# A change to a kernel

A Trainium2 kernel in Tile. Each change is traced through the code before it is run; then its result is given, and at the end why.

## The inputs

From the reference program:

~~~python
kernel_name = 'mk_perceiver_d1_seqx_r8_d5b9d4'
~~~

The reference program's inputs, by name, type and shape:

~~~text
x: float32 [16, 64, 256]
ctx_2048: float32 [16, 1601, 256]
L0_xattn_ln_w: float32 [256]
L0_xattn_ln_b: float32 [256]
L0_xattn_wq: float32 [2048, 256]
L0_xattn_wq_scale: float32 []
L0_xattn_q_in_scale: float32 [256]
L0_xattn_wqx: float32 [2048, 256]
L0_xattn_wqx_scale: float32 []
L0_xattn_qx_in_scale: float32 [256]
L0_xattn_wk: float32 [1024, 256]
L0_xattn_wk_scale: float32 []
L0_xattn_k_in_scale: float32 [256]
L0_xattn_wv: float32 [1024, 256]
L0_xattn_wv_scale: float32 []
L0_xattn_v_in_scale: float32 [256]
L0_xattn_w_kv_x: float32 [2048, 256]
L0_xattn_qln_w: float32 [128]
L0_xattn_qln_b: float32 [128]
L0_xattn_kln_w: float32 [128]
L0_xattn_kln_b: float32 [128]
L0_xattn_qxln_w: float32 [128]
L0_xattn_qxln_b: float32 [128]
L0_xattn_kxln_w: float32 [128]
L0_xattn_kxln_b: float32 [128]
L0_xattn_wproj: float32 [256, 4096]
L0_xattn_proj_w_scale: float32 []
L0_xattn_proj_in_scale: float32 []
L0_xattn_proj_smooth: float32 [4096]
L0_attn_attn_norm_w: float32 [256]
L0_attn_ffn_norm_w: float32 [256]
L0_attn_qkv_w: float32 [768, 256]
L0_attn_o_w: float32 [256, 256]
L0_attn_ffn_up_w: float32 [1024, 256]
L0_attn_ffn_down_w: float32 [256, 512]
L0_ffn_gate_w: float32 [704, 256]
L0_ffn_up_w: float32 [704, 256]
L0_ffn_down_w: float32 [256, 704]
L0_ffn_gate_s: float32 [704]
L0_ffn_up_s: float32 [704]
L0_ffn_down_s: float32 [256]
~~~

## The kernel

This version passes the check below.

~~~python
import heapq
import itertools
import math
from contextlib import ExitStack
import numpy as np
import concourse.bacc as bacc
import concourse.bass as bass
import concourse.tile as tile
from concourse import bass_isa, mybir
from concourse.bass_utils import run_bass_kernel_spmd
from concourse.masks import make_identity
F32 = mybir.dt.float32
F32R = mybir.dt.float32r
BF16 = mybir.dt.bfloat16
U16 = mybir.dt.uint16
AF = mybir.ActivationFunctionType
ALU = mybir.AluOpType
AX = mybir.AxisListType
PSUM = bass.MemoryType.PSUM
P = 128
B, S, H = 16, 64, 256
T = 1601
NH, G, D = 16, 8, 128
NT = B * S // P
NP = 4
NC = (T + P - 1) // P
TAIL = T - (NC - 1) * P
EPS = 1e-5
FP8_MAX = 448.0
INTER = 704
CHUNKS = [(0, 128), (128, 128), (256, 128), (384, 128), (512, 96), (608, 96)]
C_ATT = 1.0 / math.sqrt(D)
ROUND = 1.5 * 2.0**23
MASKED = -1e30
SCHEDULE = {
    0: (-9, [4, 11, 18, 25], [-1, 1, 14, 21]),
    1: (26, [36, 47, 58, 71], [40, 51, 62, 74]),
}
_COLS = {}
_N = 0
for _name, _w in [
    ("ln_w", 2), ("ln_b", 2), ("s_q", 2), ("s_k", 2), ("s_v", 2), ("s_qx", 2), ("smooth", 32),
    ("qln_w", 1), ("qln_b", 1), ("kln_w", 1), ("kln_b", 1), ("qxln_w", 1), ("qxln_b", 1), ("kxln_w", 1), ("kxln_b", 1),
    ("gate_s", 6), ("up_s", 6), ("wq_s", 1), ("wk_s", 1), ("wv_s", 1), ("wqx_s", 1), ("p_in", 1), ("p_w", 1),
]:
    _COLS[_name] = slice(_N, _N + _w)
    _N += _w
NCOL = _N
def body(tc, ctx, a):
    nc = tc.nc
    V, A, PE, GP = nc.vector, nc.scalar, nc.tensor, nc.gpsimd
    const = ctx.enter_context(tc.tile_pool(name="const", bufs=1))
    small = ctx.enter_context(tc.tile_pool(name="small", bufs=8))
    wp = ctx.enter_context(tc.tile_pool(name="wp", bufs=7))
    ctxp = ctx.enter_context(tc.tile_pool(name="ctxp", bufs=4))
    kp = ctx.enter_context(tc.tile_pool(name="kp", bufs=2))
    pp = ctx.enter_context(tc.tile_pool(name="pp", bufs=5))
    qp = ctx.enter_context(tc.tile_pool(name="qp", bufs=2))
    one = ctx.enter_context(tc.tile_pool(name="one", bufs=1))
    dram = ctx.enter_context(tc.tile_pool(name="dram", bufs=2, space=bass.MemoryType.DRAM))
    ps_mm = ctx.enter_context(tc.tile_pool(name="ps_mm", bufs=2, space=PSUM))
    ps_tr = ctx.enter_context(tc.tile_pool(name="ps_tr", bufs=2, space=PSUM))
    ps_s = ctx.enter_context(tc.tile_pool(name="ps_s", bufs=2, space=PSUM))
    ps_acc = ctx.enter_context(tc.tile_pool(name="ps_acc", bufs=1, space=PSUM))
    def tr_tile(name, dt=F32):
        return ps_tr.tile([P, 512], dt, tag="tr", name=name)
    def s_tile(name):
        return ps_s.tile([P, 512], F32, tag="s", name=name)
    heap, count = [], itertools.count()
    def spawn(step, rank, gen):
        heapq.heappush(heap, (step, rank, next(count), gen))
    def at(step, rank, fn):
        def once():
            fn()
            yield 1
        spawn(step, rank, once())
    def run():
        while heap:
            step, rank, _, gen = heapq.heappop(heap)
            wait = next(gen, None)
            if wait is not None:
                heapq.heappush(heap, (step + wait, rank, next(count), gen))
    xs_in = a["x"].rearrange("(i p) h -> i p h", p=P)
    xr = [const.tile([P, H], F32, tag=f"x{i}", name=f"x{i}") for i in range(NT)]
    nc.scalar.dma_start(out=xr[0], in_=xs_in[0])
    vec = const.tile([P, NCOL], F32, tag="vec", name="vec")
    nc.scalar.dma_start(out=vec, in_=a["vec"])
    w_kvT = a["w_kv_x"].rearrange("(k p) o -> p k o", p=P)
    wkx = const.tile([P, 2, 1024], F32, tag="wkx", name="wkx")
    def col(name, j=0):
        s = _COLS[name].start + j
        return vec[:, s : s + 1]
    ident = const.tile([P, P], F32, tag="ident", name="ident")
    make_identity(nc, ident)
    identb = const.tile([P, P], BF16, tag="identb", name="identb")
    V.tensor_copy(identb, ident)
    nhalf = const.tile([P, 8], F32, tag="nhalf", name="nhalf")
    GP.memset(nhalf, -0.5)
    rsc = const.tile([P, 40], F32, tag="rsc", name="rsc")
    s0 = _COLS["s_q"].start
    V.reciprocal(rsc, vec[:, s0 : s0 + 40])
    w0 = _COLS["wq_s"].start
    wsq = const.tile([P, 4], F32, tag="wsq", name="wsq")
    V.tensor_tensor(wsq, vec[:, w0 : w0 + 4], vec[:, w0 : w0 + 4], ALU.mult)
    pscale = const.tile([P, 1], F32, tag="pscale", name="pscale")
    V.tensor_tensor(pscale, col("p_in"), col("p_w"), ALU.mult)
    rows = const.tile([P, 3, H], F32, tag="rows", name="rows")
    shp = const.tile([P, 32 + 8 + P], F32, tag="shp", name="shp")
    rope, hmask, cmask = shp[:, 0:32], shp[:, 32:40], shp[:, 40 : 40 + P]
    tern = dram.tile([P, 3072], BF16, tag="tern", name="tern", bufs=1)
    wmean = const.tile([P, 3], F32, tag="wmean", name="wmean")
    def more_constants():
        for i in range(1, NT):
            nc.sync.dma_start(out=xr[i], in_=xs_in[i])
        nc.sync.dma_start(out=rows, in_=a["rows"].partition_broadcast(P))
        nc.sync.dma_start(out=shp, in_=a["shapes"])
    def rsqrt(out, in_, scale, g):
        n = in_.shape[0]
        ve = small.tile([P, 8], F32, tag="ve", name="ve")
        if scale is None:
            GP.tensor_scalar(ve[:n, :g], in_, EPS, None, ALU.add)
        else:
            GP.tensor_scalar(ve[:n, :g], in_, scale, EPS, ALU.mult, ALU.add)
        GP.tensor_tensor(out, ve[:n, :g], nhalf[:n, :g], ALU.pow)
    def norm_stats(src, g, w, scale=None, scale_sq=None):
        st = small.tile([P, 4, 6], F32, tag="st", name="st")
        mv = small.tile([P, 4, 2], F32, tag="mv", name="mv")
        rs = small.tile([P, 4], F32, tag="rs", name="rs")
        for j in range(g):
            V.bn_stats(st[:, j, :], src[:, j * w : (j + 1) * w])
            V.bn_aggr(mv[:, j, :], st[:, j, :])
        rsqrt(rs[:, :g], mv[:, :g, 1], None if scale is None else scale_sq, g)
        if scale is not None:
            GP.tensor_scalar(rs[:, :g], rs[:, :g], scale, None, ALU.mult)
        return mv, rs
    def norm_apply(out, src, stats, g, w):
        mv, rs = stats
        for j in range(g):
            V.tensor_scalar(
                out[:, j * w : (j + 1) * w], src[:, j * w : (j + 1) * w],
                mv[:, j, 0:1], rs[:, j : j + 1], ALU.subtract, ALU.mult,
            )
    def quant_tile():
        return qp.tile([P, 512], F32, tag="q_y", name="q_y")
    def fp8_round(y, emit):
        n = y.shape[1]
        yb = qp.tile([P, 512], BF16, tag="q_yb", name="q_yb")[:, :n]
        V.tensor_scalar(yb, y, FP8_MAX, -FP8_MAX, ALU.min, ALU.max)
        e = qp.tile([P, 512], U16, tag="q_e", name="q_e", bufs=1)[:, :n]
        V.tensor_single_scalar(e, yb.bitcast(U16), 0x7F80, ALU.bitwise_and)
        m = qp.tile([P, 512], BF16, tag="q_m", name="q_m", bufs=1)[:, :n]
        V.tensor_scalar(m, e.bitcast(BF16), 2.0**-6, 1.5 * 2.0**20, ALU.max, ALU.mult)
        V.tensor_tensor(y, yb, m, ALU.add)
        emit(y, m)
    def piece(name, *parts):
        t = wp.tile([P, 1024], F32, tag="w", name=name)
        for view, src in parts:
            nc.sync.dma_start(out=view(t), in_=src)
        return t
    def cols_of(name, o, n):
        return a[name].rearrange("(k p) o -> p k o", p=P)[:, :, o : o + n]
    def v2(t):
        return t.rearrange("p (k o) -> p k o", k=2)
    def raw_piece(kind, p):
        if kind in ("wq", "wqx"):
            return piece(kind, (v2, cols_of(kind, 512 * p, 512)))
        if kind == "wkv":
            return piece(
                kind, (lambda t: v2(t)[:, :, 0:256], cols_of("wk", 256 * p, 256)),
                (lambda t: v2(t)[:, :, 256:512], cols_of("wv", 256 * p, 256)),
            )
        return piece(
            "wproj",
            (lambda t: t.rearrange("p (f o) -> p f o", f=4),
             a["wproj"][512 * p : 512 * (p + 1), :].rearrange("(f p) o -> p f o", p=P)),
        )
    halves = {}
    def split(kind, p):
        raw = raw_piece(kind, p)
        yield 2
        cols = {"wq": [("s_q", 0, 512)], "wqx": [("s_qx", 0, 512)], "wkv": [("s_k", 0, 256), ("s_v", 256, 256)]}
        for name, o, n in cols.get(kind, []):
            for k in range(2):
                w = v2(raw)[:, k, o : o + n]
                V.tensor_scalar(w, w, col(name, k), None, ALU.mult)
        hi = wp.tile([P, 1024], F32R, tag="w", name="w_hi")
        A.copy(hi, raw)
        lo = wp.tile([P, 1024], F32R, tag="w", name="w_lo")
        V.tensor_tensor(lo, raw, hi.bitcast(F32), ALU.subtract)
        yield 1
        d = [dram.tile([P, 1024], F32, tag=f"{kind}{p}{e}", name=f"{kind}_{e}", bufs=1) for e in range(2)]
        for e, t in enumerate((hi, lo)):
            nc.sync.dma_start(out=d[e], in_=t.bitcast(F32))
        halves[kind, p] = d
    def weights(kind, p):
        out = []
        for d in halves[kind, p]:
            t = wp.tile([P, 1024], F32R, tag="w", name=kind)
            nc.sync.dma_start(out=t.bitcast(F32), in_=d)
            out.append(t)
        return out
    def to_cat(y, exact):
        cat = qp.tile([P, 4, P], F32R if exact else F32, tag="cat", name="cat")
        def emit(t, m):
            for g in range(2):
                V.tensor_tensor(
                    cat[:, 2 * g : 2 * g + 2, :].rearrange("p h (b s) -> p b h s", b=2),
                    t[:, 256 * g : 256 * (g + 1)].rearrange("p (b h s) -> p b h s", b=2, h=2),
                    m[:, 256 * g : 256 * (g + 1)].rearrange("p (b h s) -> p b h s", b=2, h=2), ALU.subtract,
                )
        fp8_round(y, emit)
        return cat
    def project_out(i, cat, ws):
        po = s_tile("po_p")
        for h in range(4):
            for e, w in enumerate(ws):
                PE.matmul(
                    po[:, 0:H], lhsT=cat[:, h, :], rhs=w[:, h * H : (h + 1) * H],
                    start=h + e == 0, stop=h == 3 and e == len(ws) - 1,
                )
        V.scalar_tensor_tensor(xr[i], po[:, 0:H], pscale, xr[i], ALU.mult, ALU.add)
    xqs, qxs = {}, {}
    def ln_tile(i):
        st = norm_stats(xr[i], 1, H)
        yield 1
        hid = one.tile([P, H], F32, tag="hid", name="hid")
        norm_apply(hid, xr[i], st, 1, H)
        st = norm_stats(hid, 1, H)
        yield 1
        norm_apply(hid, hid, st, 1, H)
        yield 1
        tr = tr_tile("tr_x")
        for k in range(2):
            PE.transpose(tr[:, k * P : (k + 1) * P], hid[:, k * P : (k + 1) * P], ident)
        lnT = one.tile([P, 2, P], F32, tag="hid", name="lnT")
        for k in range(2):
            V.tensor_scalar(lnT[:, k, :], tr[:, k * P : (k + 1) * P], col("ln_w", k), col("ln_b", k), ALU.mult, ALU.add)
        xqs[i] = [None] * 4
        for v, name in [(3, "s_qx"), (0, "s_q"), (1, "s_k"), (2, "s_v")]:
            yield 1
            y = quant_tile()[:, 0:256]
            for k in range(2):
                V.tensor_scalar(
                    y[:, k * P : (k + 1) * P], lnT[:, k, :], rsc[:, 2 * v + k : 2 * v + k + 1], None, ALU.mult
                )
            xv = one.tile([P, 2, P], F32R if i else F32, tag=f"xq{v}", name=f"xq{v}")
            def emit(t, m, xv=xv, name=name):
                V.tensor_tensor(xv.rearrange("p k t -> p (k t)"), t, m, ALU.subtract)
                for k in range(0 if i else 2):
                    V.tensor_scalar(xv[:, k, :], xv[:, k, :], col(name, k), None, ALU.mult)
            fp8_round(y, emit)
            xqs[i][v] = xv
    def project(out, xq, ws, o, n):
        for k in range(2):
            for e, w in enumerate(ws):
                PE.matmul(
                    out, lhsT=xq[:, k, :], rhs=v2(w)[:, k, o : o + n],
                    start=k + e == 0, stop=k == 1 and e == len(ws) - 1,
                )
    def heads(xq, ws, scale, scale_sq, lw, lb, out_t):
        ps = s_tile("ps_q")
        project(ps, xq, ws, 0, 512)
        qn = qp.tile([P, 512], F32, tag="qn", name="qn")
        A.copy(qn, ps)
        yield 1
        st = norm_stats(qn, 4, D, scale=scale, scale_sq=scale_sq)
        yield 1
        norm_apply(qn, qn, st, 4, D)
        yield 1
        tr = tr_tile("tr_q")
        for h in range(4):
            PE.transpose(tr[:, h * P : (h + 1) * P], qn[:, h * P : (h + 1) * P], ident)
        A.activation(
            out_t().rearrange("p b h s -> p h b s"), tr.rearrange("p (h b s) -> p h b s", h=4, b=2),
            AF.Identity, bias=lb, scale=lw,
        )
    def queries(i, p):
        ws = weights("wqx", p) if i else [raw_piece("wqx", p)]
        yield 3
        if p % 2 == 0:
            qxs[i, p // 2] = qp.tile([P, 2, 8, S], F32, tag="qx", name="qx")
        out = qxs[i, p // 2]
        yield from heads(
            xqs[i][3], ws, col("wqx_s"), wsq[:, 3:4], col("qxln_w"), col("qxln_b"),
            lambda: out[:, :, 4 * (p % 2) : 4 * (p % 2) + 4, :],
        )
    def self_attention(i, p):
        st = {}
        w_q = weights("wq", p) if i else [raw_piece("wq", p)]
        yield 1
        w_kv = weights("wkv", p) if i else [raw_piece("wkv", p)]
        yield 2
        xq = xqs[i]
        def q_tile():
            st["qT"] = one.tile([P, 2, 4, S], F32, tag="qT", name="qT")
            return st["qT"]
        q = heads(xq[0], w_q, col("wq_s"), wsq[:, 0:1], col("qln_w"), col("qln_b"), q_tile)
        next(q)
        yield 1
        ps = s_tile("ps_kv")
        for v in range(2):
            project(ps[:, 256 * v : 256 * (v + 1)], xq[1 + v], w_kv, 256 * v, 256)
        kn = one.tile([P, 256], F32, tag="kn1", name="kn1")
        A.copy(kn, ps[:, 0:256])
        vs = one.tile([P, 256], F32, tag="vs1", name="vs1")
        A.activation(vs, ps[:, 256:512], AF.Copy, scale=col("wv_s"))
        next(q)
        yield 1
        next(q)
        stats = norm_stats(kn, 2, D, scale=col("wk_s"), scale_sq=wsq[:, 1:2])
        yield 1
        next(q, None)
        norm_apply(kn, kn, stats, 2, D)
        yield 1
        tr = tr_tile("tr_k")
        for g in range(2):
            PE.transpose(tr[:, g * P : (g + 1) * P], kn[:, g * P : (g + 1) * P], ident)
        kT = one.tile([P, 2, P], F32, tag="kT1", name="kT1")
        A.activation(
            kT, tr[:, 0:256].rearrange("p (g t) -> p g t", g=2), AF.Identity, bias=col("kln_b"), scale=col("kln_w")
        )
        yield 1
        sc = s_tile("sc1")
        qT = st["qT"]
        for g in range(2):
            for b in range(2):
                j = 2 * g + b
                PE.matmul(
                    sc[:, j * S : (j + 1) * S], lhsT=qT[:, b, 2 * g : 2 * g + 2, :].rearrange("p h s -> p (h s)"),
                    rhs=kT[:, g, b * S : (b + 1) * S], start=True, stop=True,
                )
        mx = small.tile([P, 4], F32, tag="mx", name="mx")
        V.reduce_max(mx, sc[:, 0:256].rearrange("p (j t) -> p j t", j=4), axis=AX.X)
        nb = small.tile([P, 4], F32, tag="nb", name="nb")
        V.tensor_scalar(nb, mx, -C_ATT, None, ALU.mult)
        pr = one.tile([P, 4, S], F32, tag="pr1", name="pr1")
        sm = small.tile([P, 4], F32, tag="sm", name="sm")
        for j in range(4):
            A.activation(
                pr[:, j, :], sc[:, j * S : (j + 1) * S], AF.Exp, bias=nb[:, j : j + 1], scale=C_ATT,
                accum_out=sm[:, j : j + 1],
            )
        yield 1
        rv = small.tile([P, 4], F32, tag="rv", name="rv")
        V.reciprocal(rv, sm)
        V.tensor_tensor(pr, pr, rv.unsqueeze(2).to_broadcast([P, 4, S]), ALU.mult)
        yield 1
        tr = tr_tile("tr_p")
        for g in range(2):
            PE.transpose(tr[:, g * P : (g + 1) * P], pr[:, 2 * g : 2 * g + 2, :].rearrange("p j t -> p (j t)"), ident)
        pT = one.tile([P, 2, P], F32, tag="pT1", name="pT1")
        V.tensor_copy(pT, tr[:, 0:256].rearrange("p (g q) -> p g q", g=2))
        w_p = weights("wproj", p) if i else [raw_piece("wproj", p)]
        yield 1
        y = quant_tile()
        y5 = y.rearrange("p (g b h s) -> p b g h s", g=2, b=2, h=2)
        po = [s_tile(f"po_s{b}") for b in range(2)]
        for g in range(2):
            for b in range(2):
                PE.matmul(
                    po[b][:, g * P : (g + 1) * P], lhsT=vs[b * S : (b + 1) * S, g * D : (g + 1) * D],
                    rhs=pT[b * S : (b + 1) * S, g, :], start=True, stop=True,
                )
        r4 = rsc[:, 8 + 4 * p : 12 + 4 * p].rearrange("p (g h) -> p g h", g=2)
        for b in range(2):
            V.tensor_tensor(
                y5[:, b], po[b][:, 0:256].rearrange("p (g h s) -> p g h s", g=2, h=2),
                r4.unsqueeze(3).to_broadcast([P, 2, 2, S]), ALU.mult,
            )
        cat = to_cat(y, i > 0)
        yield 2
        project_out(i, cat, w_p)
    def rows_of(c):
        return P if c < NC - 1 else TAIL
    pairs = {}
    def unit(i, hh, bb, base):
        b = 2 * i + bb
        st = {"cxT": {}, "cxN": {}, "ps": {}, "ss": {}, "rs": {}, "kn": {}, "kT": {}, "P": {}, "pT": {}}
        pair = pairs.setdefault((i, hh), {})
        def load_T(c):
            t0 = c * P
            n = min(256, T - t0)
            t = ctxp.tile([P, 2, 256], F32, tag="ctxT", name="ctxT")
            nc.sync.dma_start(out=t[:, :, :n], in_=a["ctx"][b].rearrange("(k p) t -> p k t", p=P)[:, :, t0 : t0 + n])
            st["cxT"][c // 2] = t
        def load_N(c):
            n = rows_of(c)
            t = ctxp.tile([P, H], F32, tag="ctxN", name="ctxN")
            nc.sync.dma_start(out=t[:n, :], in_=a["ctx_n"][b][c * P : c * P + n, :])
            st["cxN"][c] = t
        def project(c):
            n, o = rows_of(c), (c % 2) * P
            ps = ps_mm.tile([P, 512], F32, tag="mm", name="ps_k")
            for k in range(2):
                PE.matmul(
                    ps[:n, :], lhsT=st["cxT"][c // 2][:, k, o : o + n], rhs=wkx[:, k, 512 * hh : 512 * (hh + 1)],
                    start=k == 0, stop=k == 1,
                )
            sq = one.tile([P, 512], F32, tag="sq", name="sq")
            A.activation(sq[:n], ps[:n], AF.Square)
            st["ps"][c], st["ss"][c] = ps, sq
        def squares(c):
            n = rows_of(c)
            ss = small.tile([P, 4], F32, tag="ss", name="ss")
            V.reduce_sum(ss[:n], st["ss"].pop(c)[:n].rearrange("p (g d) -> p g d", g=4), axis=AX.X)
            rs = small.tile([P, 4], F32, tag="rsx", name="rsx")
            rsqrt(rs[:n], ss[:n], 1.0 / D, 4)
            st["rs"][c] = rs
        def normalise(c):
            n, ps, rs = rows_of(c), st["ps"].pop(c), st["rs"].pop(c)
            kn = one.tile([P, 512], F32, tag="kn", name="kn", bufs=2)
            V.tensor_tensor(
                kn[:n].rearrange("p (g d) -> p g d", g=4), ps[:n].rearrange("p (g d) -> p g d", g=4),
                rs[:n].unsqueeze(2).to_broadcast([n, 4, D]), ALU.mult,
            )
            st["kn"][c] = kn
        def transpose_k(c):
            n, j = rows_of(c), c // 4
            kn = st["kn"].pop(c)
            if j not in st["kT"]:
                if j < 3:
                    st["kT"][j] = kp.tile([P, 4, 512], F32, tag="kT", name="kT")
                else:
                    st["kT"][j] = kp.tile([P, 4, TAIL], F32, tag="kTt", name="kTt")
            tr = tr_tile("tr_kx")
            for g in range(4):
                PE.transpose(tr[:, g * P : g * P + n], kn[:n, g * D : (g + 1) * D], ident[:n, :n])
            o = (c % 4) * P
            A.activation(
                st["kT"][j][:, :, o : o + n], tr.rearrange("p (g t) -> p g t", g=4)[:, :, 0:n],
                AF.Identity, bias=col("kxln_b"), scale=col("kxln_w"),
            )
        def score(j, g):
            w = 512 if j < 3 else TAIL
            if j not in st["P"]:
                if j < 3:
                    st["P"][j] = pp.tile([P, 4, 512], F32, tag="P", name="P")
                else:
                    st["P"][j] = pp.tile([P, 4, TAIL], F32, tag="Pt", name="Pt", bufs=2)
            if "mx" not in st:
                st["mx"] = small.tile([P, 4, 4], F32, tag="mxx", name="mxx")
                st["sm"] = small.tile([P, 4, 4], F32, tag="smx", name="smx")
            ps = s_tile("s")
            PE.matmul(
                ps[:, :w], lhsT=qxs[i, hh][:, bb, 2 * g : 2 * g + 2, :].rearrange("p h s -> p (h s)"),
                rhs=st["kT"][j][:, g, :w], start=True, stop=True,
            )
            V.tensor_scalar(
                st["P"][j][:, g, :], ps[:, :w], C_ATT, None, ALU.mult, ALU.max, accum_out=st["mx"][:, g, j : j + 1]
            )
        def maximum():
            st["nb"] = small.tile([P, 4], F32, tag="nbx", name="nbx")
            V.tensor_reduce(st["nb"], st["mx"], AX.X, ALU.max, negate=True)
        def exponent(j, g):
            pj = st["P"][j][:, g, :]
            A.activation(pj, pj, AF.Exp, bias=st["nb"][:, g : g + 1], accum_out=st["sm"][:, g, j : j + 1])
        def sums():
            rv = small.tile([P, 4], F32, tag="rvx", name="rvx")
            V.reduce_sum(rv, st["sm"], axis=AX.X)
            V.reciprocal(rv, rv)
            d = dram.tile([4, P], F32, tag="rvd", name="rvd")
            nc.sync.dma_start(out=d.rearrange("g q -> q g"), in_=rv)
            st["rvd"] = d
        def sums_in():
            d = st["rvd"]
            if bb == 0:
                pair["rvb"] = one.tile([P, 4, 2, P], F32, tag="rvb", name="rvb")
            nc.sync.dma_start(out=pair["rvb"][:, :, bb, :], in_=d.partition_broadcast(P))
        def transpose_p(c):
            n, j, o = rows_of(c), c // 4, (c % 4) * P
            tr = tr_tile("tr_px")
            for g in range(4):
                PE.transpose(tr[:n, g * P : (g + 1) * P], st["P"][j][:, g, o : o + n], ident)
            pT = one.tile([P, 512], F32, tag="pT", name="pT", bufs=2)
            if c % 2:
                V.tensor_copy(pT[:n], tr[:n])
            else:
                A.copy(pT[:n], tr[:n])
            st["pT"][c] = pT
        def accumulate(c):
            n = rows_of(c)
            if c == 0:
                st["acc"] = [ps_acc.tile([P, 512], F32, tag=f"acc{k}", name=f"acc{k}") for k in range(2)]
            pT, cx = st["pT"].pop(c), st["cxN"].pop(c)
            for k in range(2):
                PE.matmul(st["acc"][k], lhsT=cx[:n, k * P : (k + 1) * P], rhs=pT[:n], start=c == 0, stop=c == NC - 1)
            if c == NC - 1:
                if bb == 0:
                    pair["pc"] = one.tile([P, 2, 4, 2, P], F32, tag="pc", name="pc")
                A.copy(pair["pc"][:, 0, :, bb, :], st["acc"][0].rearrange("p (g q) -> p g q", g=4))
                V.tensor_copy(pair["pc"][:, 1, :, bb, :], st["acc"][1].rearrange("p (g q) -> p g q", g=4))
        for c in range(NC):
            if c % 2 == 0:
                at(base + c - 5, 0, lambda c=c: load_T(c))
            at(base + c, 2, lambda c=c: project(c))
            at(base + c, 8, lambda c=c: squares(c))
            at(base + c + 1, 1, lambda c=c: normalise(c))
            at(base + c + 2, 3, lambda c=c: transpose_k(c))
            at(base + c + 18, 0, lambda c=c: load_N(c))
            at(base + c + 20, 4, lambda c=c: transpose_p(c))
            at(base + c + 21, 5, lambda c=c: accumulate(c))
        for g in range(4):
            for j in range(3):
                at(base + 4 * j + 6 + g, 6, lambda j=j, g=g: score(j, g))
            at(base + 16 + g // 2, 7, lambda g=g: score(3, g))
            at(base + 18 + g // 2, 4.5, lambda g=g: exponent(0, g))
            at(base + 20 + g, 4.5, lambda g=g: exponent(1, g))
            at(base + 24 + g, 4.5, lambda g=g: exponent(2, g))
            at(base + 28 + g // 2, 4.5, lambda g=g: exponent(3, g))
        at(base + 18, 1, maximum)
        at(base + 31, 7, sums)
        at(base + 33, 7, sums_in)
    def pair_out(i, hh):
        pair = pairs[i, hh]
        wv = piece("wvx", (v2, w_kvT[:, :, 1024 + 512 * hh : 1536 + 512 * hh]))
        yield 1
        w_p = [weights("wproj", 4 + 2 * hh)]
        yield 1
        w_p.append(weights("wproj", 5 + 2 * hh))
        yield 1
        cats = []
        for gp in range(2):
            po = s_tile("po_x")
            for g2 in range(2):
                g = 2 * gp + g2
                for k in range(2):
                    PE.matmul(
                        po[:, g2 * 256 : (g2 + 1) * 256], lhsT=v2(wv)[:, k, g * D : (g + 1) * D],
                        rhs=pair["pc"][:, k, g].rearrange("p b q -> p (b q)"), start=k == 0, stop=k == 1,
                    )
            y = quant_tile()
            V.tensor_tensor(y, po, pair["rvb"][:, 2 * gp : 2 * gp + 2].rearrange("p g b q -> p (g b q)"), ALU.mult)
            for g2 in range(2):
                h0 = 24 + 8 * hh + 4 * gp + 2 * g2
                yg = y[:, g2 * 256 : (g2 + 1) * 256].rearrange("p (b h s) -> p b h s", b=2, h=2)
                V.tensor_tensor(yg, yg, rsc[:, h0 : h0 + 2].unsqueeze(1).unsqueeze(3).to_broadcast([P, 2, 2, S]), ALU.mult)
            cats.append(to_cat(y, True))
            yield 1
        project_out(i, cats[0], w_p[0])
        yield 1
        project_out(i, cats[1], w_p[1])
    def ternary():
        dn = a["ffn_down_w"].rearrange("(k p) o -> p k o", p=P)
        q0, o0 = cols_of("qkv_w", 0, 768), cols_of("o_w", 0, H)
        jobs = [
            (3 * H * H, [(0, q0[:, 0, :], None), (768, q0[:, 1, :], None)]),
            (H * H, [(1536, o0, 2)]),
            (512 * H, [(2048, dn, 4)]),
        ]
        for j, (n, parts) in enumerate(jobs):
            ws_ = []
            for _, src, k in parts:
                w = {0: 768, 1: 512, 2: 1024}[j]
                def view(t, w=w, k=k):
                    return t[:, :w] if k is None else t[:, :w].rearrange("p (k o) -> p k o", k=k)
                ws_.append(piece("wt", (view, src))[:, :w])
            yield 2
            asum = small.tile([P, 2], F32, tag="asum", name="asum")
            for e, w in enumerate(ws_):
                V.tensor_reduce(asum[:, e : e + 1], w, AX.X, ALU.add, apply_absolute_value=True)
            if len(ws_) == 2:
                V.tensor_tensor(asum[:, 0:1], asum[:, 0:1], asum[:, 1:2], ALU.add)
            tot = small.tile([P, 1], F32, tag="tot", name="tot")
            GP.partition_all_reduce(tot, asum[:, 0:1], P, bass_isa.ReduceOp.add)
            yield 1
            V.tensor_scalar(wmean[:, j : j + 1], tot, 1.0 / n, 1e-5, ALU.mult, ALU.max)
            ws = small.tile([P, 1], F32, tag="ws", name="ws")
            V.reciprocal(ws, wmean[:, j : j + 1])
            for (o, _, _), w in zip(parts, ws_):
                V.tensor_scalar(w, w, ws, 1.0, ALU.mult, ALU.min)
                V.tensor_scalar(w, w, -1.0, ROUND, ALU.max, ALU.add)
                q = wp.tile([P, 2048], BF16, tag="w", name="tq")[:, : w.shape[1]]
                V.tensor_scalar(q, w, ROUND, None, ALU.subtract)
                yield 1
                nc.sync.dma_start(out=tern[:, o : o + w.shape[1]], in_=q)
    def ternary_piece(o, n):
        t = wp.tile([P, 2048], BF16, tag="w", name="tern_w")[:, :n]
        nc.sync.dma_start(out=t, in_=tern[:, o : o + n])
        return t
    def b1(name, dt=F32):
        return one.tile([P, 256 if dt == F32 else 512], dt, tag="b1", name=name, bufs=4)
    def b2(name):
        return one.tile([P, 512], F32, tag="b2", name=name, bufs=3)
    def b2b(name):
        return one.tile([P, 512], F32, tag="b2b", name=name, bufs=2)
    def rmsnorm(src, wrow, name):
        sq = b1("sq3")
        ss = small.tile([P, 1], F32, tag="ss3", name="ss3")
        A.activation(sq, src, AF.Square, accum_out=ss)
        rs = small.tile([P, 1], F32, tag="rs1", name="rs1")
        rsqrt(rs, ss, 1.0 / H, 1)
        yield 1
        h = b1(name)
        V.scalar_tensor_tensor(h, src, rs, wrow, ALU.mult, ALU.mult)
        return h
    def act_quant(src, w, j):
        am = small.tile([P, 1], F32, tag="am", name="am")
        V.tensor_reduce(am, src, AX.X, ALU.max, apply_absolute_value=True)
        V.tensor_scalar(am, am, 1e-5, None, ALU.max)
        sc = small.tile([P, 1], F32, tag="asc", name="asc")
        V.reciprocal(sc, am)
        V.tensor_scalar(sc, sc, 127.0, None, ALU.mult)
        f = small.tile([P, 1], F32, tag="fsc", name="fsc")
        V.tensor_scalar(f, am, wmean[:, j : j + 1], 1.0 / 127.0, ALU.mult, ALU.mult)
        u = b2("aq_u")
        V.tensor_scalar(u[:, :w], src, sc, 127.0, ALU.mult, ALU.min)
        V.tensor_scalar(u[:, :w], u[:, :w], -128.0, ROUND, ALU.max, ALU.add)
        q = b1("aq_q", BF16)
        V.tensor_scalar(q[:, :w], u[:, :w], ROUND, None, ALU.subtract)
        yield 1
        tr = tr_tile("tr_aq", BF16)
        for k in range(w // P):
            PE.transpose(tr[:, k * P : (k + 1) * P], q[:, k * P : (k + 1) * P], identb)
        qT = b1("aq_t", BF16)
        V.tensor_copy(qT[:, :w], tr[:, :w])
        yield 1
        return qT.rearrange("p (k t) -> p k t", k=4), f
    outs = a["out"].rearrange("(i p) h -> i p h", p=P)
    def last_parts(i, start):
        st = norm_stats(xr[i], 1, H)
        yield 1
        xa = one.tile([P, H], F32, tag="xa", name="xa")
        norm_apply(xa, xr[i], st, 1, H)
        h = yield from rmsnorm(xa, rows[:, 0, :], "h")
        tqkv = ternary_piece(0, 1536).rearrange("p (k o) -> p k o", k=2)
        hT, f = yield from act_quant(h, H, 0)
        ps = s_tile("ps_qk3")
        for k in range(2):
            PE.matmul(ps, lhsT=hT[:, k, :], rhs=tqkv[:, k, 0:512], start=k == 0, stop=k == 1)
        qk = b2("qk")
        A.activation(qk, ps, AF.Copy, scale=f)
        ps = s_tile("ps_v3")
        for k in range(2):
            PE.matmul(ps[:, 0:256], lhsT=hT[:, k, :], rhs=tqkv[:, k, 512:768], start=k == 0, stop=k == 1)
        vx = one.tile([P, 16, 17], F32, tag="vx", name="vx")
        GP.memset(vx[:, :, 16:17], 1.0)
        A.activation(vx[:, :, 0:16], ps[:, 0:256].rearrange("p (h d) -> p h d", h=16), AF.Copy, scale=f)
        yield 1
        q4 = qk.rearrange("p (h e d) -> p h e d", h=32, e=2)
        r1, r2 = b2("r1"), b2("r2")
        GP.tensor_tensor(
            r1.rearrange("p (h d) -> p h d", h=32), qk.rearrange("p (h d) -> p h d", h=32),
            rope[:, 0:16].unsqueeze(1).to_broadcast([P, 32, 16]), ALU.mult,
        )
        r24 = r2.rearrange("p (h e d) -> p h e d", h=32, e=2)
        for e in range(2):
            V.tensor_tensor(
                r24[:, :, e, :], q4[:, :, 1 - e, :],
                rope[:, 16 + 8 * e : 24 + 8 * e].unsqueeze(1).to_broadcast([P, 32, 8]), ALU.mult,
            )
        yield 1
        V.tensor_tensor(r1, r1, r2, ALU.add)
        yield 1
        tr = tr_tile("tr_qk")
        for j in range(4):
            PE.transpose(tr[:, j * P : (j + 1) * P], r1[:, j * P : (j + 1) * P], ident)
        qkT = one.tile([P, 768], F32, tag="t3", name="qkT")[:, 0:512]
        A.copy(qkT, tr)
        yield 1
        cx = one.tile([P, H], F32, tag="cx3", name="cx3")
        def quarter(j, c):
            qm = b2b("qm").rearrange("p (h t) -> p h t", h=4)
            V.tensor_tensor(
                qm, qkT[:, j * P : (j + 1) * P].unsqueeze(1).to_broadcast([P, 4, P]),
                hmask[:, 4 * c : 4 * c + 4].unsqueeze(2).to_broadcast([P, 4, P]), ALU.mult,
            )
            yield 1
            sc = s_tile("sc3")
            for h in range(4):
                PE.matmul(
                    sc[:, h * P : (h + 1) * P], lhsT=qm[:, h, :], rhs=qkT[:, 256 + j * P : 256 + (j + 1) * P],
                    start=True, stop=True,
                )
            sm = b2("sm3").rearrange("p (h t) -> p h t", h=4)
            V.tensor_tensor(
                sm, sc.rearrange("p (h t) -> p h t", h=4), cmask.unsqueeze(1).to_broadcast([P, 4, P]), ALU.add
            )
            mx = small.tile([P, 4], F32, tag="mx3", name="mx3")
            V.reduce_max(mx, sm, axis=AX.X)
            V.tensor_tensor(sm, sm, mx.unsqueeze(2).to_broadcast([P, 4, P]), ALU.subtract)
            yield 1
            A.activation(sm, sm, AF.Exp, scale=0.25)
            yield 1
            tr = tr_tile("tr_p3")
            for h in range(4):
                PE.transpose(tr[:, h * P : (h + 1) * P], sm[:, h, :], ident)
            pT = b2b("pT3")
            A.copy(pT, tr)
            yield 1
            av = s_tile("av")
            for h in range(4):
                PE.matmul(
                    av[:, h * 17 : (h + 1) * 17], lhsT=pT[:, h * P : (h + 1) * P], rhs=vx[:, 8 * j + 4 * c + h, :],
                    start=True, stop=True,
                )
            av3 = av[:, 0 : 4 * 17].rearrange("p (h d) -> p h d", h=4)
            rv = small.tile([P, 4], F32, tag="rv3", name="rv3")
            V.reciprocal(rv, av3[:, :, 16])
            o = 128 * j + 64 * c
            V.tensor_tensor(
                cx[:, o : o + 64].rearrange("p (h d) -> p h d", h=4), av3[:, :, 0:16],
                rv.unsqueeze(2).to_broadcast([P, 4, 16]), ALU.mult,
            )
        s0 = start + 9
        for n in range(4):
            spawn(s0 + 3 * n, 5.6, quarter(n // 2, n % 2))
        yield 3 * 3 + 5
        to = ternary_piece(1536, 512).rearrange("p (k o) -> p k o", k=2)
        yield 1
        cT, f = yield from act_quant(cx, H, 1)
        po = s_tile("po_o")
        for k in range(2):
            PE.matmul(po[:, 0:H], lhsT=cT[:, k, :], rhs=to[:, k, :], start=k == 0, stop=k == 1)
        V.scalar_tensor_tensor(xa, po[:, 0:H], f, xa, ALU.mult, ALU.add)
        w_up = [piece("wup", (lambda t: t, cols_of("ffn_up_w", 0, 1024)[:, k, :])) for k in range(2)]
        yield 1
        hn = yield from rmsnorm(xa, rows[:, 1, :], "hn")
        yield 1
        tr = tr_tile("tr_hn")
        for k in range(2):
            PE.transpose(tr[:, k * P : (k + 1) * P], hn[:, k * P : (k + 1) * P], ident)
        hnT = b1("hnT").rearrange("p (k t) -> p k t", k=2)
        V.tensor_copy(hnT.rearrange("p k t -> p (k t)"), tr[:, 0:256])
        yield 1
        pg, pu = s_tile("ps_g3"), s_tile("ps_u3")
        for o, ps in ((0, pg), (512, pu)):
            for k in range(2):
                PE.matmul(ps, lhsT=hnT[:, k, :], rhs=w_up[k][:, o : o + 512], start=k == 0, stop=k == 1)
        sg = b2("sg")
        A.activation(sg, pg, AF.Silu)
        V.tensor_tensor(sg, sg, pu, ALU.mult)
        yield 1
        tdn = ternary_piece(2048, 1024).rearrange("p (k o) -> p k o", k=4)
        sT, f = yield from act_quant(sg, 512, 2)
        po = s_tile("po_d")
        for k in range(4):
            PE.matmul(po[:, 0:H], lhsT=sT[:, k, :], rhs=tdn[:, k, :], start=k == 0, stop=k == 3)
        V.scalar_tensor_tensor(xa, po[:, 0:H], f, xa, ALU.mult, ALU.add)
        V.tensor_tensor(xr[i], xr[i], xa, ALU.add)
        st = norm_stats(xr[i], 1, H)
        yield 1
        w_gu = [
            piece("w_ff", (lambda t: v2(t[:, 0:768]), cols_of(name, 0, 384))) for name in ("gate_w", "up_w")
        ]
        xn = b1("xn3")
        norm_apply(xn, xr[i], st, 1, H)
        yield 1
        tr = tr_tile("tr_xn")
        for k in range(2):
            PE.transpose(tr[:, k * P : (k + 1) * P], xn[:, k * P : (k + 1) * P], ident)
        xT = b1("xT3").rearrange("p (k t) -> p k t", k=2)
        V.tensor_copy(xT.rearrange("p k t -> p (k t)"), tr[:, 0:256])
        yield 1
        hd = one.tile([P, 768], F32, tag="t3", name="hd3").rearrange("p (c t) -> p c t", c=6)
        for c, (c0, n) in enumerate(CHUNKS):
            if c == 3:
                w_gu = [
                    piece("w_ff", (lambda t: v2(t[:, 0:640]), cols_of(name, 384, 320))) for name in ("gate_w", "up_w")
                ]
                yield 2
            c1 = c0 if c < 3 else c0 - 384
            pgu = s_tile("pgu")
            for e in range(2):
                w = v2(w_gu[e][:, 0 : 768 if c < 3 else 640])
                for k in range(2):
                    PE.matmul(
                        pgu[:n, e * P : (e + 1) * P], lhsT=w[:, k, c1 : c1 + n], rhs=xT[:, k, :],
                        start=k == 0, stop=k == 1,
                    )
            sgc = one.tile([P, P], F32, tag="sgc", name="sgc", bufs=2)
            A.activation(sgc[:n], pgu[:n, 0:P], AF.Silu, scale=col("gate_s", c)[:n])
            V.scalar_tensor_tensor(hd[:n, c, :], pgu[:n, P : 2 * P], col("up_s", c)[:n], sgc[:n], ALU.mult, ALU.mult)
            yield 1
        w_dn = [
            piece("w_dn", (lambda t: t.rearrange("p (c o) -> p c o", c=4),
                           a["down_w"][0:512, :].rearrange("(c p) o -> p c o", p=P))),
            piece("w_dn", (lambda t: t[0:96, 0:512].rearrange("p (c o) -> p c o", c=2),
                           a["down_w"][512:704, :].rearrange("(c p) o -> p c o", p=96))),
        ]
        yield 2
        po = s_tile("po_f")
        for c, (c0, n) in enumerate(CHUNKS):
            w = w_dn[c // 4]
            PE.matmul(
                po[:, 0:H], lhsT=hd[:n, c, :], rhs=w[:n, (c % 4) * H : (c % 4 + 1) * H],
                start=c == 0, stop=c == len(CHUNKS) - 1,
            )
        ot = b1("ot3")
        V.tensor_tensor(ot, po[:, 0:H], rows[:, 2, :], ALU.mult)
        V.tensor_tensor(ot, ot, xr[i], ALU.add)
        nc.sync.dma_start(out=outs[i], in_=ot)
    def centre(hh):
        for k in range(2):
            w3 = wkx[:, k, 512 * hh : 512 * (hh + 1)].rearrange("p (g d) -> p g d", g=4)
            wm = small.tile([P, 4], F32, tag="wm", name="wm")
            V.reduce_sum(wm, w3, axis=AX.X)
            V.tensor_scalar(wm, wm, 1.0 / D, None, ALU.mult)
            V.tensor_tensor(w3, w3, wm.unsqueeze(2).to_broadcast([P, 4, D]), ALU.subtract)
    def load_wkx(hh):
        nc.sync.dma_start(out=wkx[:, :, 512 * hh : 512 * (hh + 1)], in_=w_kvT[:, :, 512 * hh : 512 * (hh + 1)])
    load_wkx(0)
    at(-6, 2, lambda: centre(0))
    at(6, 0, lambda: load_wkx(1))
    at(9, 9, lambda: centre(1))
    at(-1, 0, more_constants)
    EX = 5.5
    for i in range(NT):
        base = 52 * i
        for hh in range(2):
            for bb in range(2):
                unit(i, hh, bb, base + 26 * hh + 13 * bb)
            spawn(base + 26 * hh + 13 + 38 - 3, 5.2, pair_out(i, hh))
        ln0, sa0, qx0 = SCHEDULE[i] if i in SCHEDULE else (base - 33, [base - 20 + 13 * p for p in range(4)], [base - 16 + 13 * p for p in range(4)])
        spawn(ln0, EX, ln_tile(i))
        for p in range(4):
            spawn(sa0[p] - 3, EX, self_attention(i, p))
            spawn(qx0[p] - 3, EX, queries(i, p))
        spawn(base + 83, 5.6, last_parts(i, base + 83))
    spawn(60, 5.7, ternary())
    order = [(kind, p) for p in range(4) for kind in ("wq", "wkv", "wqx", "wproj")]
    order[4:4], order[14:14] = [("wproj", 4), ("wproj", 5)], [("wproj", 6), ("wproj", 7)]
    for n, (kind, p) in enumerate(order):
        spawn(10 + 11 * n // 5, 5.8, split(kind, p))
    run()
def _shapes():
    inv = (1.0 / np.float32(10000.0) ** (np.arange(0, 16, 2, dtype=np.float32) / np.float32(16))).astype(np.float32)
    fr = np.outer(np.arange(S, dtype=np.float32), inv).astype(np.float32)
    cos, sin = np.cos(fr).astype(np.float32), np.sin(fr).astype(np.float32)
    out = np.zeros((P, 32 + 8 + P), np.float32)
    out[:, 0:32] = np.tile(np.concatenate([cos, cos, -sin, sin], axis=1), (2, 1))
    r = np.arange(P)
    out[:, 32:40] = r[:, None] // 16 == np.arange(8)[None, :]
    seen = (r[:, None] // 8 == r[None, :] // 8) & (r[None, :] <= r[:, None])
    out[:, 40:] = np.where(seen, 0.0, MASKED)
    return out
def kernel(**inputs):
    n = {k: np.asarray(v) for k, v in inputs.items()}
    X, ATT, FF = "L0_xattn_", "L0_attn_", "L0_ffn_"
    def t(a):
        return np.ascontiguousarray(np.swapaxes(a, -1, -2))
    vec = np.zeros((P, NCOL), np.float32)
    def put(name, arr):
        vec[:, _COLS[name]] = arr
    for name in ("ln_w", "ln_b"):
        put(name, n[X + name].reshape(2, P).T)
    for name in ("q", "k", "v", "qx"):
        put("s_" + name, n[f"{X}{name}_in_scale"].reshape(2, P).T)
        put(f"w{name}_s", n[f"{X}w{name}_scale"].reshape(1, 1))
    put("smooth", n[X + "proj_smooth"].reshape(32, P).T)
    for name in ("qln", "kln", "qxln", "kxln"):
        for e in ("_w", "_b"):
            put(name + e, n[X + name + e].reshape(P, 1))
    for name in ("gate_s", "up_s"):
        for c, (c0, w) in enumerate(CHUNKS):
            vec[:w, _COLS[name].start + c] = n[FF + name][c0 : c0 + w]
    put("p_in", n[X + "proj_in_scale"].reshape(1, 1))
    put("p_w", n[X + "proj_w_scale"].reshape(1, 1))
    arrays = {
        "x": np.ascontiguousarray(n["x"].reshape(B * S, H)),
        "ctx": t(n["ctx_2048"]),
        "ctx_n": n["ctx_2048"],
        "vec": vec,
        "rows": np.stack([n[ATT + "attn_norm_w"], n[ATT + "ffn_norm_w"], n[FF + "down_s"]]),
        "shapes": _shapes(),
        "wq": t(n[X + "wq"]),
        "wqx": t(n[X + "wqx"]),
        "wk": t(n[X + "wk"]),
        "wv": t(n[X + "wv"]),
        "w_kv_x": t(n[X + "w_kv_x"]),
        "wproj": t(n[X + "wproj"]),
        "qkv_w": t(n[ATT + "qkv_w"]),
        "o_w": t(n[ATT + "o_w"]),
        "ffn_up_w": t(n[ATT + "ffn_up_w"]),
        "ffn_down_w": t(n[ATT + "ffn_down_w"]),
        "gate_w": t(n[FF + "gate_w"]),
        "up_w": t(n[FF + "up_w"]),
        "down_w": t(n[FF + "down_w"]),
    }
    nc = bacc.Bacc("TRN2", target_bir_lowering=False, num_devices=1)
    aps = {k: nc.dram_tensor(f"in_{k}", v.shape, F32, kind="ExternalInput").ap() for k, v in arrays.items()}
    aps["out"] = nc.dram_tensor("out_0", (B * S, H), F32, kind="ExternalOutput").ap()
    with tile.TileContext(nc) as tc, ExitStack() as ctx:
        body(tc, ctx, aps)
    r = run_bass_kernel_spmd(nc, [{f"in_{k}": v for k, v in arrays.items()}], core_ids=[0])
    return r.results[0]["out_0"].reshape(B, S, H)
~~~

## The check

Each version is built for the chip and then run in the instruction-level simulator with its race detector on. The run must end, and the outputs must be finite and agree with the reference within bounds. A version can fail by a data race, a semaphore race, a deadlock, NaN or inf, wrong values, a read of memory that it has not written, or a refusal by the build. The simulator fills memory that was never written with NaN and refuses most reads of bytes that still belong to an earlier tile. Tile gives a tile its slot at its first write; tiles of one tag take their slots in the order in which the code first writes them, while other ready work may be reordered; a deadlock over slots is found when the kernel is built.

## Change 1, to the kernel above

~~~diff
--- before.py
+++ after.py
@@ -33,7 +33,7 @@
 ROUND = 1.5 * 2.0**23
 MASKED = -1e30
 SCHEDULE = {
-    0: (-9, [4, 11, 18, 25], [-1, 1, 14, 21]),
+    0: (-9, [4, 11, 18, 25], [-3, -2, 14, 21]),
     1: (26, [36, 47, 58, 71], [40, 51, 62, 74]),
 }
 _COLS = {}
@@ -51,10 +51,10 @@
     V, A, PE, GP = nc.vector, nc.scalar, nc.tensor, nc.gpsimd
     const = ctx.enter_context(tc.tile_pool(name="const", bufs=1))
     small = ctx.enter_context(tc.tile_pool(name="small", bufs=8))
-    wp = ctx.enter_context(tc.tile_pool(name="wp", bufs=7))
+    wp = ctx.enter_context(tc.tile_pool(name="wp", bufs=9))
     ctxp = ctx.enter_context(tc.tile_pool(name="ctxp", bufs=4))
-    kp = ctx.enter_context(tc.tile_pool(name="kp", bufs=2))
-    pp = ctx.enter_context(tc.tile_pool(name="pp", bufs=5))
+    kp = ctx.enter_context(tc.tile_pool(name="kp", bufs=3))
+    pp = ctx.enter_context(tc.tile_pool(name="pp", bufs=20))
     qp = ctx.enter_context(tc.tile_pool(name="qp", bufs=2))
     one = ctx.enter_context(tc.tile_pool(name="one", bufs=1))
     dram = ctx.enter_context(tc.tile_pool(name="dram", bufs=2, space=bass.MemoryType.DRAM))
@@ -372,7 +372,12 @@
         project_out(i, cat, w_p)
     def rows_of(c):
         return P if c < NC - 1 else TAIL
-    pairs = {}
+    pairs, mark = {}, {}
+    def behind(ins, other):
+        tc.add_manual_dep(
+            ins.ins, other.ins.name,
+            mybir.DependencyInfo(mybir.DependencyClass.NoSync, mybir.DependencyReason.DATA), reason="order",
+        )
     def unit(i, hh, bb, base):
         b = 2 * i + bb
         st = {"cxT": {}, "cxN": {}, "ps": {}, "ss": {}, "rs": {}, "kn": {}, "kT": {}, "P": {}, "pT": {}}
@@ -409,79 +414,79 @@
         def normalise(c):
             n, ps, rs = rows_of(c), st["ps"].pop(c), st["rs"].pop(c)
             kn = one.tile([P, 512], F32, tag="kn", name="kn", bufs=2)
-            V.tensor_tensor(
+            mark["kn"] = V.tensor_tensor(
                 kn[:n].rearrange("p (g d) -> p g d", g=4), ps[:n].rearrange("p (g d) -> p g d", g=4),
                 rs[:n].unsqueeze(2).to_broadcast([n, 4, D]), ALU.mult,
             )
             st["kn"][c] = kn
         def transpose_k(c):
-            n, j = rows_of(c), c // 4
-            kn = st["kn"].pop(c)
-            if j not in st["kT"]:
-                if j < 3:
-                    st["kT"][j] = kp.tile([P, 4, 512], F32, tag="kT", name="kT")
-                else:
-                    st["kT"][j] = kp.tile([P, 4, TAIL], F32, tag="kTt", name="kTt")
+            n, kn = rows_of(c), st["kn"].pop(c)
             tr = tr_tile("tr_kx")
             for g in range(4):
                 PE.transpose(tr[:, g * P : g * P + n], kn[:n, g * D : (g + 1) * D], ident[:n, :n])
-            o = (c % 4) * P
+            kT = kp.tile([P, 4, P], F32, tag="kT", name="kT")
             A.activation(
-                st["kT"][j][:, :, o : o + n], tr.rearrange("p (g t) -> p g t", g=4)[:, :, 0:n],
+                kT[:, :, 0:n], tr.rearrange("p (g t) -> p g t", g=4)[:, :, 0:n],
                 AF.Identity, bias=col("kxln_b"), scale=col("kxln_w"),
             )
-        def score(j, g):
-            w = 512 if j < 3 else TAIL
-            if j not in st["P"]:
-                if j < 3:
-                    st["P"][j] = pp.tile([P, 4, 512], F32, tag="P", name="P")
-                else:
-                    st["P"][j] = pp.tile([P, 4, TAIL], F32, tag="Pt", name="Pt", bufs=2)
-            if "mx" not in st:
-                st["mx"] = small.tile([P, 4, 4], F32, tag="mxx", name="mxx")
-                st["sm"] = small.tile([P, 4, 4], F32, tag="smx", name="smx")
+            st["kT"][c] = kT
+        def score(c):
+            n, kT = rows_of(c), st["kT"].pop(c)
             ps = s_tile("s")
-            PE.matmul(
-                ps[:, :w], lhsT=qxs[i, hh][:, bb, 2 * g : 2 * g + 2, :].rearrange("p h s -> p (h s)"),
-                rhs=st["kT"][j][:, g, :w], start=True, stop=True,
-            )
-            V.tensor_scalar(
-                st["P"][j][:, g, :], ps[:, :w], C_ATT, None, ALU.mult, ALU.max, accum_out=st["mx"][:, g, j : j + 1]
-            )
+            for g in range(4):
+                PE.matmul(
+                    ps[:n, g * P : (g + 1) * P], lhsT=kT[:, g, 0:n],
+                    rhs=qxs[i, hh][:, bb, 2 * g : 2 * g + 2, :].rearrange("p h s -> p (h s)"), start=True, stop=True,
+                )
+            pc = pp.tile([P, 512], F32, tag="P", name="P")
+            A.activation(pc[:n], ps[:n], AF.Copy, scale=C_ATT)
+            if c == 0:
+                st["M"] = one.tile([P, 512], F32, tag="M", name="M")
+                V.tensor_copy(st["M"], ps)
+            else:
+                V.tensor_tensor(st["M"][:n], ps[:n], st["M"][:n], ALU.max)
+            st["P"][c] = pc
+        def turned(what, op):
+            tr = tr_tile("tr_m")
+            for g in range(4):
+                PE.transpose(tr[:, g * P : (g + 1) * P], st[what][:, g * P : (g + 1) * P], ident)
+            r = small.tile([P, 4], F32, tag="red", name="red")
+            V.tensor_reduce(r, tr.rearrange("p (g t) -> p g t", g=4), AX.X, op)
+            return r
+        def out_rows(r):
+            d = dram.tile([4, P], F32, tag="rowd", name="rowd", bufs=4)
+            nc.sync.dma_start(out=d.rearrange("g q -> q g"), in_=r)
+            return d
         def maximum():
-            st["nb"] = small.tile([P, 4], F32, tag="nbx", name="nbx")
-            V.tensor_reduce(st["nb"], st["mx"], AX.X, ALU.max, negate=True)
-        def exponent(j, g):
-            pj = st["P"][j][:, g, :]
-            A.activation(pj, pj, AF.Exp, bias=st["nb"][:, g : g + 1], accum_out=st["sm"][:, g, j : j + 1])
+            r = turned("M", ALU.max)
+            V.tensor_scalar(r, r, C_ATT, None, ALU.mult)
+            st["mxd"] = out_rows(r)
+        def maximum_in():
+            st["mx"] = one.tile([P, 4, P], F32, tag="mx", name="mx", bufs=2)
+            nc.sync.dma_start(out=st["mx"], in_=st["mxd"].partition_broadcast(P))
+        def exponent(c):
+            n, pc = rows_of(c), st["P"][c]
+            ins = V.tensor_tensor(pc[:n], pc[:n], st["mx"][:n].rearrange("p g q -> p (g q)"), ALU.subtract)
+            behind(ins, mark["kn"])
+            A.activation(pc[:n], pc[:n], AF.Exp)
+            if c == 1:
+                st["S"] = one.tile([P, 512], F32, tag="S", name="S")
+                GP.tensor_tensor(st["S"], st["P"][0], pc, ALU.add)
+            elif c > 1:
+                GP.tensor_tensor(st["S"][:n], st["S"][:n], pc[:n], ALU.add)
         def sums():
-            rv = small.tile([P, 4], F32, tag="rvx", name="rvx")
-            V.reduce_sum(rv, st["sm"], axis=AX.X)
-            V.reciprocal(rv, rv)
-            d = dram.tile([4, P], F32, tag="rvd", name="rvd")
-            nc.sync.dma_start(out=d.rearrange("g q -> q g"), in_=rv)
-            st["rvd"] = d
+            r = turned("S", ALU.add)
+            V.reciprocal(r, r)
+            st["rvd"] = out_rows(r)
         def sums_in():
-            d = st["rvd"]
             if bb == 0:
                 pair["rvb"] = one.tile([P, 4, 2, P], F32, tag="rvb", name="rvb")
-            nc.sync.dma_start(out=pair["rvb"][:, :, bb, :], in_=d.partition_broadcast(P))
-        def transpose_p(c):
-            n, j, o = rows_of(c), c // 4, (c % 4) * P
-            tr = tr_tile("tr_px")
-            for g in range(4):
-                PE.transpose(tr[:n, g * P : (g + 1) * P], st["P"][j][:, g, o : o + n], ident)
-            pT = one.tile([P, 512], F32, tag="pT", name="pT", bufs=2)
-            if c % 2:
-                V.tensor_copy(pT[:n], tr[:n])
-            else:
-                A.copy(pT[:n], tr[:n])
-            st["pT"][c] = pT
+            nc.sync.dma_start(out=pair["rvb"][:, :, bb, :], in_=st["rvd"].partition_broadcast(P))
         def accumulate(c):
             n = rows_of(c)
             if c == 0:
                 st["acc"] = [ps_acc.tile([P, 512], F32, tag=f"acc{k}", name=f"acc{k}") for k in range(2)]
-            pT, cx = st["pT"].pop(c), st["cxN"].pop(c)
+            pT, cx = st["P"].pop(c), st["cxN"].pop(c)
             for k in range(2):
                 PE.matmul(st["acc"][k], lhsT=cx[:n, k * P : (k + 1) * P], rhs=pT[:n], start=c == 0, stop=c == NC - 1)
             if c == NC - 1:
@@ -496,20 +501,14 @@
             at(base + c, 8, lambda c=c: squares(c))
             at(base + c + 1, 1, lambda c=c: normalise(c))
             at(base + c + 2, 3, lambda c=c: transpose_k(c))
+            at(base + c + 3, 6, lambda c=c: score(c))
             at(base + c + 18, 0, lambda c=c: load_N(c))
-            at(base + c + 20, 4, lambda c=c: transpose_p(c))
+            at(base + c + 20, 1.5, lambda c=c: exponent(c))
             at(base + c + 21, 5, lambda c=c: accumulate(c))
-        for g in range(4):
-            for j in range(3):
-                at(base + 4 * j + 6 + g, 6, lambda j=j, g=g: score(j, g))
-            at(base + 16 + g // 2, 7, lambda g=g: score(3, g))
-            at(base + 18 + g // 2, 4.5, lambda g=g: exponent(0, g))
-            at(base + 20 + g, 4.5, lambda g=g: exponent(1, g))
-            at(base + 24 + g, 4.5, lambda g=g: exponent(2, g))
-            at(base + 28 + g // 2, 4.5, lambda g=g: exponent(3, g))
-        at(base + 18, 1, maximum)
-        at(base + 31, 7, sums)
-        at(base + 33, 7, sums_in)
+        at(base + 16, 4, maximum)
+        at(base + 18, 0.5, maximum_in)
+        at(base + 33, 4, sums)
+        at(base + 35, 0.5, sums_in)
     def pair_out(i, hh):
         pair = pairs[i, hh]
         wv = piece("wvx", (v2, w_kvT[:, :, 1024 + 512 * hh : 1536 + 512 * hh]))
@@ -809,13 +808,13 @@
         for hh in range(2):
             for bb in range(2):
                 unit(i, hh, bb, base + 26 * hh + 13 * bb)
-            spawn(base + 26 * hh + 13 + 38 - 3, 5.2, pair_out(i, hh))
+            spawn(base + 26 * hh + 13 + 41 - 3, 5.2, pair_out(i, hh))
         ln0, sa0, qx0 = SCHEDULE[i] if i in SCHEDULE else (base - 33, [base - 20 + 13 * p for p in range(4)], [base - 16 + 13 * p for p in range(4)])
         spawn(ln0, EX, ln_tile(i))
         for p in range(4):
             spawn(sa0[p] - 3, EX, self_attention(i, p))
             spawn(qx0[p] - 3, EX, queries(i, p))
-        spawn(base + 83, 5.6, last_parts(i, base + 83))
+        spawn(base + 86, 5.6, last_parts(i, base + 86))
     spawn(60, 5.7, ternary())
     order = [(kind, p) for p in range(4) for kind in ("wq", "wkv", "wqx", "wproj")]
     order[4:4], order[14:14] = [("wproj", 4), ("wproj", 5)], [("wproj", 6), ("wproj", 7)]
~~~

### Trace

1. Hunks in order.
- SCHEDULE[0]: the first two `queries` targets move from -1, 1 to -3, -2.
- Pools: `wp` 7→9, `kp` 2→3, `pp` 5→20.
- `mark` and `behind` are new, adding a NoSync edge.
- `normalise` records its instruction in `mark["kn"]`.
- `transpose_k` writes one [P,4,P] `kT` per chunk.
- `score(c)` puts keys on partitions and queries on the free dim, with running maximum `M`.
- `turned`, `out_rows`, `maximum`, `maximum_in`, `exponent`, `sums` are new or rewritten (tags red, rowd, mx, S, M); `transpose_p` and tag pT are gone.
- `accumulate` reads `st["P"]`.
- Steps of `at` change; `pair_out` and `last_parts` move 3 later.

2. Is there space? Bytes per partition:
- const: 8192+280+8192+512+256+32+160+16+4+3072+672+12, about 21472 padded.
- small: 20 tags at 32 plus one at 96 is about 736, and rounding up to 768 times 8 gives 6144.
- wp 9×4096 = 36864. ctxp 4×3072 = 12288. kp 3×2048 = 6144. pp 20×2048 = 40960.
- qp: 4096+2048+1024+1024+4096+4096+8192 = 24576.
- one: hid 1024, xq 4096, qT 2048, five of 1024 = 5120, sq 2048, kn 4096, M 2048, mx 4096, S 2048, rvb 4096, pc 8192, b1 4096, b2 6144, b2b 4096, xa 1024, vx 1088, t3 3072, cx3 1024, sgc 1024, in all 60480.

The sum is 208928 against about 212992 (208 KiB). The same sum for the passing code (small 7424, wp 28672, kp 18464, pp 43040, one 56384) is 212320, so the new one is smaller by 3392. PSUM remains 2+2+2+2 = 8 banks.

3. Are the early queries' inputs there? `ln_tile(0)` starts at -9: stats -9, norm -8, norm -7, lnT and `xqs[0]` at -6, `xqs[0][3]` at -5. `queries(0,0)` spawns at -6 and yields 3, so it reads `xqs[0][3]` at -3. `queries(0,1)` reads it at -2, and `qxs[0,0]` was created at -3. Their halves of qx are written at 0 and 1.

4. Score now runs earlier (`base + c + 3`) and reads all eight heads at once. Is qx complete?
- i=0, hh=0: written 0 and 1, read 3.
- i=0, hh=1: second half 24, read 29.
- i=1: second half 51+3 = 54, rank 5.5; read at 55. hh=1: 77, read 81.
- i≥2: p=1 at base-3+3 = base, read base+3; p=3 at base+26, read base+29.

All writes precede in the trace. Slots of qx: pair last read is pair base+28; the reusing tile is first written at pair base+39 in steady state, and at 43 against 28 for i=1.

5. Score shapes. lhsT `kT[:, g, 0:n]` is K=128, M=n; rhs is [128,128]; output `ps[:n, g*128:...]`, four disjoint column ranges filling one 2 KiB bank. Each is a lone start/stop matmul, so clearing the bank's bits by the next start harms nothing: the Trainium skill (PSUM page) says bits are cleared, not data. n=65 at c=12 touches only rows 0-64, and every reader uses `[:n]`. The copy by A and the max by V read one bank, and Tile serialises two engines on a bank. `V.tensor_tensor` has one PSUM input, as allowed.

6. Is `M` fully written? At c=0 n=128, so `V.tensor_copy(st["M"], ps)` fills [128,512]. c=1..11 update all rows, c=12 rows 0-64. `turned` transposes each 128×128 block to [q, key] and reduces over keys, giving [q, g]. Multiplying by positive C_ATT after the max equals the scaled maximum up to rounding. `maximum` is at base+16 rank 4, after score(12) at base+15. The next unit's M is first written at base+16 rank 6, so one buffer suffices.

7. The row trip: `d.rearrange("g q -> q g")` receives r [128,4], and `d.partition_broadcast(P)` gives [P,4,P], flattened (g q), the same column order as `P`. Write at base+16, read at base+18, through a tracked DRAM tile. `mx` lives base+18 to base+32; the next arrives at base+31, and there are two slots.

8. Exponent and sums. c=0: subtract, Exp. c=1: `GP.tensor_tensor(st["S"], st["P"][0], pc, ...)`. Is P[0] still in the dict? exponent(1) is base+21 rank 1.5, while accumulate(0) pops at rank 5 of that step. Both are full 128 rows and already exponentiated, so S is wholly written. c=7 adds all rows; c=12 adds `[:65]`. GP touches SBUF only. `sums` runs at base+33; the next unit's S starts at base+34. The reduction yields [q,g] sums, then the reciprocal and the same layout as the former rvd.

9. Do 20 P slots suffice? Chunk c is written at base+c+3 rank 6 and released after accumulate at base+c+21 rank 5. Units abut at 13 steps, so one tile enters per step and 18 are live. kT: made at c+2, used at c+3 after the next is made, so 2 of 3. rowd: two uses per unit, each short.

10. accumulate: `cx[:n]` by keys and `pT[:n]` [keys, (g q)], the old layout. It runs base+21+c after exponent at base+20+c. acc: 0 at +21, 12 at +33, next unit +34.

11. Pair consumers. With pair base B, pc is complete at B+46 and rvb at B+48; `pair_out` spawns at B+51 and reads both at B+54, B+55. Next pair writes pc at B+59 and rvb at B+61. `project_out` runs at B+56, B+57; for hh=1 that is base+82, base+83, before `last_parts` at base+86.

12. wp slots, one tag. Steady worst step, base+27 mod 52: pair_out 1+2+2, self-attention w_p 2, w_dn 2 from last_parts: 9, exactly the slots. At step 54: pair 5, split hi and lo 2, w_p 2: again 9. At 34 the self-attention takes 5 and split up to 4: 9. Users such as the PE projections need no further slot of this tag before freeing, so likely nothing closes a circle.

13. `behind`: could the edge point forward and form a cycle? The exponent is rank 1.5, normalise rank 1, so `mark["kn"]` always names an instruction traced before it, first set at step 1 and first used at 20. Both are on Vector, whose queue is in order, so NoSync costs no data order. The argument order matches dependent first, then the name it follows. No data passes over this edge; P to subtract and subtract to Exp keep their tracked dependencies.

14. Weighing. No missing writer, slot cycle, layout mismatch or space excess was found. The riskiest new access is `st["P"][0]` in exponent(1), closed by rank 1.5 against `at(base + c + 21, 5, ... accumulate(c))`. The remaining doubts are the tight 9 wp slots and the manual edge. The forecast is a pass.

Verdict before the run: it passes the check (chance of passing: 87 in 100).

### Result

The version passed the check. It also gave the right result on a Trainium2 chip.

## Why change 1 passed

A near version read memory that it had not written, or went out of bounds:

~~~text
RuntimeError: Attempt to read data for sbuf tensor qx_233 (id: 62) accessed memory that's uninitialized
~~~

From that version to this one:

~~~diff
--- before.py
+++ after.py
@@ -34,5 +34,5 @@
 MASKED = -1e30
 SCHEDULE = {
-    0: (-9, [4, 11, 18, 25], [-1, 1, 14, 21]),
+    0: (-9, [4, 11, 18, 25], [-3, -2, 14, 21]),
     1: (26, [36, 47, 58, 71], [40, 51, 62, 74]),
 }
@@ -52,5 +52,5 @@
     const = ctx.enter_context(tc.tile_pool(name="const", bufs=1))
     small = ctx.enter_context(tc.tile_pool(name="small", bufs=8))
-    wp = ctx.enter_context(tc.tile_pool(name="wp", bufs=7))
+    wp = ctx.enter_context(tc.tile_pool(name="wp", bufs=9))
     ctxp = ctx.enter_context(tc.tile_pool(name="ctxp", bufs=4))
     kp = ctx.enter_context(tc.tile_pool(name="kp", bufs=3))
@@ -463,5 +463,5 @@
             st["mxd"] = out_rows(r)
         def maximum_in():
-            st["mx"] = one.tile([P, 4, P], F32, tag="mx", name="mx")
+            st["mx"] = one.tile([P, 4, P], F32, tag="mx", name="mx", bufs=2)
             nc.sync.dma_start(out=st["mx"], in_=st["mxd"].partition_broadcast(P))
         def exponent(c):
@@ -508,6 +508,6 @@
         at(base + 16, 4, maximum)
         at(base + 18, 0.5, maximum_in)
-        at(base + 34, 4, sums)
-        at(base + 36, 0.5, sums_in)
+        at(base + 33, 4, sums)
+        at(base + 35, 0.5, sums_in)
     def pair_out(i, hh):
         pair = pairs[i, hh]
~~~

The easiest place to break is the first `score(c)` of the first pair. It now runs at `base + c + 3`, step 3 for chunk 0. Its loop over four g reads all eight heads of `qxs[0, 0]`. Each `queries` call fills four heads, and writes them three steps after its `SCHEDULE` target.

In this version the targets -3 and -2 put the writes at steps 0 and 1, before step 3. `xqs[0][3]`, which they need, is made at -5. Later pairs also write first: 24 before 29, 54 before 55, 77 before 81, then base before base+3.

The near version kept -1 and 1, so the halves were written at 2 and 4. `score(0)` at step 3 was thus traced before the second write, and Tile had no earlier writer to order it behind. The message names `qx_233` as uninitialized. It does not name the reader; likely that was this matmul at g = 2.

The kernel before the change stood with -1 and 1 because its first `score(j, g)` ran at base+6, after step 4. The deciding rule comes from the code, with the message as support: in traced order each read must follow the write of its bytes.

The other three differing hunks explain no unwritten `qx`; their separate effect was not run.

The trace in hindsight. The forecast was right. Steps 3 and 4 decided it: qx halves written at 0 and 1, read at 3. Step 2 is false in "20 tags at 32 plus one at 96 is about 736": the code has 21 such tags, which gives 768, so the 6144 and the total 208928 stand. Its sum for the passing code leaves the 1040-byte tiles `kTt` and `Pt` unpadded; padded to 1056 bytes, two slots each, they make 212384, so the new version is smaller by 3456 and the conclusion stands. Step 14 put the riskiest access at `st["P"][0]`; the near run shows that `qxs[0, 0]` was the one that broke with the targets -1 and 1. Step 12's "nothing closes a circle" was asserted rather than traced, though its three counts of 9 recount correctly. The pass settles the doubts about the nine `wp` slots and the manual edge for this build and run.

To carry over. When a consumer is moved earlier or starts reading a whole tile at once, compare its first step with the step of the last partial write, above all in a hand-set start-up schedule that differs from the steady formula.
